# Two-layer transformer with persistent-memory attention, ternary feed-forward and grouped-query attention

A Trainium2 kernel in raw Bass, and a series of changes to it. Each change is traced through the code, then its result is given.

Each engine runs its own instruction stream, and semaphores alone order the streams. The tensor engine first fills six PSUM banks as a ring in the sequence of `ORDER`; `filled` announces a bank and `rel` hands it back. A loop of 12 steps then runs eight feed-forward tiles and, in banks 6 and 7, 13 shade units that transpose the remaining layer 1 weights and split them into an F32R high part and a remainder. The attention that follows takes 16 iterations over batch and key-value head, passing banks 6 and 7 by the counts of `full` and `free`. SBUF buffers sit at fixed offsets and many share bytes, so the same semaphores also decide when an address may change owner.

## The inputs

The reference program's inputs, by name, type and shape:

~~~text
L0_attn_seq: float32 [4, 256, 256]
L0_attn_w_norm: float32 [256]
L0_attn_w_qkv: float32 [256, 6144]
L0_attn_w_out: float32 [2048, 256]
L0_attn_pm: float32 [2, 32, 16, 64]
L0_ffn_weight: float32 [256, 256]
L0_ffn_bias: float32 [256]
L0_ffn_ln_gamma: float32 [256]
L0_ffn_ln_beta: float32 [256]
L1_attn_w_qkv: float32 [2560, 256]
L1_attn_w_o: float32 [256, 2048]
L1_ffn_w_fc: float32 [1024, 256]
L1_ffn_w_proj: float32 [256, 1024]
~~~

## The kernel

This version passes the check below. Parts that the changes do not touch are left out, as marked.

~~~python
from contextlib import ExitStack
import numpy as np
import concourse.bass as bass
from concourse import mybir
F32 = mybir.dt.float32
F32R = mybir.dt.float32r
BF16 = mybir.dt.bfloat16
ALU = mybir.AluOpType
ACT = mybir.ActivationFunctionType
AX = mybir.AxisListType
P = 128
B, SEQ, DIM = 4, 256, 256
KC = DIM // P
H, DH = 32, 64
HKV = 4
HG = H // HKV
HC = H * DH // P
QKV1 = (H + 2 * HKV) * DH
FF = 4 * DIM
THETA = 10000.0
EPS_LN, EPS_BIT = 1e-5, 1e-6
EPS_RMS = float(np.finfo(np.float32).eps)
MAGIC = 1.5 * 2.0 ** 23
MASKED = -1e30
WQ0_PIECES = 4
RING = 6
ITS = B * HKV
UNITS = 6
C_ID, C_MASK, C_EVEN, C_ONE, C_QC, C_QS, C_KC, C_KS = (P * i for i in range(8))
C_ALL = 8 * P
# ... lines 31 to 49 left out
ORDER = ([("wq0T", j) for j in range(HC // 2)] + [("yT0", b) for b in range(B)]
# ... lines 51 to 54 left out
RING_QKV = 5
assert len(ORDER) % RING == 0
UNIT = {key: n for n, key in enumerate(ORDER)}
RELEASES = {"yT0": "act", "ffn0T": "act", "wq0T": "act", "score0": "dve", "qkvT": "dve", "probT0": "act",
            "out0": "dve", "fcT": "act", "projT": "act", "yT1": "dve"}
HI = {u: sum(w in ("qkvT", "yT1") for w, _ in ORDER[:n + 1]) for u, n in UNIT.items()}
def released(engine, n):
    return sum(RELEASES[what] == engine for what, _ in ORDER[:n + 1])
def build(nc, seq, w_qkv0, w_out0, pm, w_ffn0, bias0, w_qkv1, w_o1, w_fc, w_proj, vec, const, out):
    with ExitStack() as ctx:
        def sb(name, shape, dt=F32):
            return ctx.enter_context(nc.sbuf_tensor(name, shape, dt))
        def sem(name):
            return ctx.enter_context(nc.semaphore(name))
        bank = [ctx.enter_context(nc.psum_tensor(f"bank{i}", [P, 512], F32)) for i in range(8)]
# ... lines 70 to 91 left out
        def at(name, offset, shape, dt=F32):
            ends[0] = max(ends[0], offset + 4 * int(np.prod(shape[1:])))
            return nc.alloc_sbuf_tensor_at(name, shape, dt, offset=base + offset)
        K = 1024
# ... lines 96 to 105 left out
        wout0 = at("wout0", 88 * K, [P, HC, DIM])
        wq0 = at("wq0", 104 * K, [P, KC, H * DH])
        y1 = at("y1", 104 * K, [P, B, 2, DIM])
        ffn_h = [at(f"ffn_h{t}", k * K, [P, FF]) for t, k in enumerate((104, 112, 108, 116, 120, 124, 128, 132))]
        kT = [at(f"kT{i}", 104 * K + 2 * K * i, [P, 2, SEQ], F32R) for i in range(2)]
        k_nat = at("k_nat", 108 * K, [P, 2, 2, 2, DH])
        rope_k = at("rope_k", 110 * K, [P, 2, 2, DH])
        v = [at(f"v{i}", 111 * K + K // 2 * i, [P, 2, DH]) for i in range(2)]
        oT = [at(f"oT_{w}", 112 * K + 4 * K * i, [P, 4, SEQ], F32R) for i, w in enumerate(("hi", "lo"))]
        nat_qkv = at("nat_qkv", 120 * K, [P, QKV1 // P, DIM])
        qT = [at(f"qT{i}", 120 * K + 8 * K * i, [P, HG, SEQ], F32R) for i in range(2)]
        xb = [at(f"xb_{w}", 136 * K + 2 * K * i, [P, 4, P], F32R) for i, w in enumerate(("hi", "lo"))]
        hT = [[at(f"hT{i}_{w}", 140 * K + 8 * K * i + 4 * K * j, [P, FF // P, P], F32R) for j, w in enumerate(("hi", "lo"))]
              for i in range(2)]
        prob = [at(f"prob{i}", 140 * K + 2 * K * i, [P, 512]) for i in range(3)]
        probT = [at(f"probT{i}", 146 * K + 2 * K * i, [P, 512]) for i in range(3)]
        o_n = at("o_n", 152 * K, [P, 2, 512])
        yT_full = at("yT_full", 156 * K, [P, B, 512])
        q_nat = at("q_nat", 156 * K, [P, 2, HG, 2, DH])
        nat_proj = at("nat_proj", 164 * K, [P, 2, FF])
        rope_a = at("rope_a", 164 * K, [P, 2, 512])
        rope_b = at("rope_b", 168 * K, [P, 2, 512])
        nat_fc = at("nat_fc", 180 * K, [P, FF // P, DIM])
        nat_o = at("nat_o", 172 * K, [P, 2, H * DH])
        nat_ffn0 = at("nat_ffn0", 172 * K, [P, 2, DIM])
        ffn0T = at("ffn0T", 174 * K, [P, KC, DIM], F32R)
        pmn = at("pmn", 176 * K, [H, 2, 2, 2, DH])
        wq0T = at("wq0T", 140 * K, [P, 4, 512])
        m0 = at("m0", 148 * K, [2 * H + 1, DIM])
        gT = at("gT", 149 * K, [2 * H, DIM])
        g0 = at("g0", 150 * K, [P, KC, 2 * H])
        blk_k = at("blk_k", 151 * K, [P, HC * 68])
        assert base + ends[0] <= nc.sbuf_usable_end
        ld = {n: sem("ld_" + n) for n in ("x", "cst", "vec", "bias", "pm", "ffn0", "wout", "qkv", "o", "fc", "proj", "rope")}
        ld_wq0 = [sem(f"ld_wq0_{i}") for i in range(WQ0_PIECES)]
        s_dve, s_pool = sem("s_dve"), sem("s_pool")
        filled = sem("filled")
        rel = {"act": sem("rel_act"), "dve": sem("rel_dve")}
        full_done, x_hi = sem("full_done"), sem("x_hi")
        hi_done = sem("hi_done")
        root_in, root_out = sem("root_in"), sem("root_out")
        const_done = sem("const_done")
        y0_done, y1_done = sem("y0_done"), sem("y1_done")
        sum_in, sum_out = sem("sum_in"), sem("sum_out")
        tern0, tern_fc, tern_proj = sem("tern0"), sem("tern_fc"), sem("tern_proj")
        lo0_done = sem("lo0_done")
        zeroed, pm_full, blk_done = sem("zeroed"), sem("pm_full"), sem("blk_done")
        gT_done, g_T = sem("gT_done"), sem("g_T")
        g_mm, g_done, m_full, m_done = sem("g_mm"), sem("g_done"), sem("m_full"), sem("m_done")
        e_in, e_out, prob0 = sem("e_in"), sem("e_out"), sem("prob0")
        f_fac, f_fc, f_gelu, f_norm, f_y, f_T, f_hi, f_lo, f_out, f_add = (
            sem("f_" + n) for n in ("fac", "fc", "gelu", "norm", "y", "T", "hi", "lo", "out", "add"))
        sh_full, sh_hi, sh_done = sem("sh_full"), sem("sh_hi"), sem("sh_done")
        xb_done = sem("xb_done")
        full = {6: sem("full6"), 7: sem("full7")}
        free = {6: sem("free6"), 7: sem("free7")}
        qn_done, kn_done = sem("qn_done"), sem("kn_done")
        s_full, s_max, s_exp, t_full, t_done, pv_done = (sem(n) for n in
                                                         ("s_full", "s_max", "s_exp", "t_full", "t_done", "pv_done"))
        rs_done, normed, oT_hi = sem("rs_done"), sem("normed"), sem("oT_hi")
        stored = sem("stored")
        block = ctx.enter_context(nc.Block())
        FILLS = {7: ["q0", "oT0", "qT0", "qT2", "qT3", "wo0"], 6: ["q1", "kv", "qT1", "oT1", "kT", "wo1"]}
        BEFORE, FIRST, INNER, LAST, AFTER = range(5)
        def place(what, it, kind):
            b = 7 if what in FILLS[7] else 6
            there = [w for w in FILLS[b] if (w[0:2] in ("oT", "wo") and kind in (INNER, LAST, AFTER))
                     or (w[0] in "qk" and kind in (BEFORE, FIRST, INNER))]
            before = {BEFORE: 0, FIRST: 4, LAST: (ITS - 1) * 6 + 2, AFTER: (ITS - 1) * 6 + 4}
            return b, (before[kind] if kind in before else it * 6 + 2) + there.index(what)
        def iterations(engine, iteration):
            iteration(0, 0, FIRST)
            with engine.Fori(1, ITS - 1, 2) as it:
                iteration(it, 1, INNER)
                iteration(it + 1, 0, INNER)
            iteration(ITS - 1, 1, LAST)
        def unit_heads(u):
            return (4, 4 * u, P) if u < 2 else (2, 2 * (u - 2), 2 * P)
        TILES = 8
        STEPS = TILES + 4
        SHADE = [("qkvT", j) for j in range(RING_QKV, QKV1 // 256)] + [("woT", j) for j in range(HC // 2)]
        SHADE_QKV = QKV1 // 256 - RING_QKV
        SHADE_STEPS = {0: (0, 1), 1: (2, 3), 2: (4, 5), 3: (6, 7), 4: (8, 9), 5: (10, 11), 6: (12,)}
        PROJECT_STEPS = {7: ("q0", "q1"), 8: ("kv",)}
        TURN_STEPS = {9: ("qT0", "qT1"), 10: ("qT2", "qT3"), 11: ("kT",)}
        def shade_places(n):
            what, j = SHADE[n]
            src = bank[6 + n % 2][:, :].rearrange("p (k n) -> p k n", k=2)
            if what == "qkvT":
                return [w[:, :, 256 * j:256 * j + 256] for w in qkvT], src
            return [w[:, 2 * j:2 * j + 2, :] for w in woT], src
        @block.sync
        def _(sp):
            sp.dma_start(cst[:, 0:C_QC], const[:, 0:C_QC]).then_inc(ld["cst"], 16)
            for w in range(2):
                for d in range(2):
                    sp.dma_start(pmn[:, w, :, d, :], pm[w, :, 0:2, :]).then_inc(ld["pm"], 16)
            wq0_cols = w_qkv0.rearrange("(c p) n -> p c n", p=P)
            piece = H * DH // WQ0_PIECES
            for i in range(WQ0_PIECES):
                sp.dma_start(wq0[:, :, piece * i:piece * i + piece],
                             wq0_cols[:, :, piece * i:piece * i + piece]).then_inc(ld_wq0[i], 16)
                if i == 0:
                    sp.dma_start(x[:, :, :, :], seq.rearrange("b (p e) d -> p b e d", e=2)).then_inc(ld["x"], 16)
            sp.dma_start(nat_ffn0[:, :, :], w_ffn0.rearrange("(c p) i -> p c i", p=P)).then_inc(ld["ffn0"], 16)
            sp.dma_start(nat_fc[:, :, :], w_fc.rearrange("(c p) n -> p c n", p=P)).then_inc(ld["fc"], 16)
            sp.dma_start(nat_proj[:, :, :], w_proj.rearrange("(c p) n -> p c n", p=P)).then_inc(ld["proj"], 16)
            sp.dma_start(wout0[:, :, :], w_out0.rearrange("(c p) n -> p c n", p=P)).then_inc(ld["wout"], 16)
            sp.dma_start(nat_qkv[:, :, :], w_qkv1.rearrange("(c p) n -> p c n", p=P)).then_inc(ld["qkv"], 16)
            sp.dma_start(cst[:, C_QC:C_ALL], const[:, C_QC:C_ALL]).then_inc(ld["rope"], 16)
            sp.wait_ge(filled, UNIT[("out0", B - 1)] + 1)
            sp.dma_start(nat_o[:, :, :], w_o1.rearrange("(c p) n -> p c n", p=P)).then_inc(ld["o"], 16)
            for b, w in ((7, "wo0"), (6, "wo1")):
                sp.wait_ge(free[b], place(w, ITS, AFTER)[1] + 1)
            sp.dma_start(out.rearrange("b (p e) d -> p b e d", e=2), x[:, :, :, :]).then_inc(stored, 16)
            sp.wait_ge(stored, 16)
        @block.scalar
        def _(act):
            act.dma_start(vecs[:, :, :], vec).then_inc(ld["vec"], 16)
            act.dma_start(m0[2 * H:2 * H + 1, :], bias0.rearrange("(a n) -> a n", a=1)).then_inc(ld["bias"], 16)
            def unit(what, j=0):
                n = UNIT[(what, j)]
                act.wait_ge(filled, n + 1)
                return bank[n % RING]
# ... lines 230 to 238 left out
            for j in range(HC // 2):
                ps = unit("wq0T", j)
                if j >= 4:
                    act.wait_ge(g_mm, j - 3)
                nc.scalar.activation(wq0T[:, j % 4, :], ps[:, :], ACT.Copy).then_inc(rel["act"], 1)
            act.wait_ge(ld["vec"], 16)
            for b in range(B):
# ... lines 246 to 258 left out
            def fc_T(j):
                ps = unit("fcT", j)
                nc.scalar.activation(fcT[:, :, 256 * j:256 * j + 256], ps[:, :].rearrange("p (k n) -> p k n", k=KC),
                                     ACT.Identity, bias=neg_magic[:, 0:1]).then_inc(rel["act"], 1)
            fc_T(0)
            fc_T(1)
            act.wait_ge(e_in, 1)
            nc.scalar.activation(small[:, 1, :], small[:, 0, :], ACT.Exp).then_inc(e_out, 1)
            def qkv_hi(j):
                ps = unit("qkvT", j)
                nc.scalar.activation(qkvT[0][:, :, 256 * j:256 * j + 256], ps[:, :].rearrange("p (k n) -> p k n", k=KC),
                                     ACT.Copy).then_inc(hi_done, 1)
            def y1_hi(b):
                ps = unit("yT1", b)[:, :].rearrange("p (k e t) -> p k t e", k=KC, e=2)
                for k in range(KC):
                    ins = nc.scalar.activation(xT[0][:, k, SEQ * b:SEQ * b + SEQ].rearrange("p (t e) -> p t e", e=2),
                                               ps[:, k, :, :], ACT.Copy)
                ins.then_inc(hi_done, 1)
            for what, j in ORDER[UNIT[("fcT", 2)]:UNIT[("yT1", 2)]]:
# ... lines 278 to 283 left out
                elif what == "probT0":
                    ps = unit("probT0")
                    nc.scalar.activation(probT0[0:2 * H, :], ps[0:2 * H, :], ACT.Copy).then_inc(rel["act"], 1)
                elif what == "qkvT":
                    qkv_hi(j)
                elif what == "yT1":
                    y1_hi(j)
            def hi_lo_T(what, it, kind, par):
                b, n = place(what, it, kind)
                act.wait_ge(full[b], n + 1)
                if what == "kT":
                    dst = kT[par][:, :, :]
                    src = bank[b][:, :].rearrange("p (s t) -> p s t", s=2)
                else:
                    j = int(what[2])
                    c, h = j // 2, 4 * (j % 2)
                    dst = qT[par][:, h:h + 4, P * c:P * c + P]
                    src = bank[b][:, :].rearrange("p (h t) -> p h t", h=4)
                nc.scalar.activation(dst, src, ACT.Copy).then_inc(free[b], 1)
            def gelu(t):
                act.wait_ge(f_fc, t + 1)
                for half in range(2):
                    ins = nc.scalar.activation(ffn_h[t][:, 512 * half:512 * half + 512],
                                               bank[2 * (t % 2) + half][:, :], ACT.Gelu, scale=ffac[:, t, 0:1])
                ins.then_inc(f_gelu, 1)
            def hidden_hi(t, half):
                if 0 <= t < TILES:
                    act.wait_ge(f_T, 2 * t + half + 1)
                    nc.scalar.activation(hT[t % 2][0][:, 4 * half:4 * half + 4, :],
                                         bank[4][:, :].rearrange("p (k n) -> p k n", k=4),
                                         ACT.Copy).then_inc(f_hi, 1)
            def hidden_y(t):
                act.wait_ge(f_norm, t + 1)
                nc.scalar.activation(ffn_h[t][:, :], ffn_h[t][:, :], ACT.Identity, bias=ffac[:, t, 4:5],
                                     scale=ffac[:, t, 3:4]).then_inc(f_y, 1)
            act.wait_ge(f_fac, 1)
            for step in range(STEPS):
                hidden_hi(step - 3, 0)
                if 0 <= step - 2 < TILES:
                    hidden_y(step - 2)
                hidden_hi(step - 3, 1)
                if step < TILES:
                    gelu(step)
                if step == 1:
                    y1_hi(2)
                    y1_hi(3)
                for n in SHADE_STEPS.get(step, ()):
                    act.wait_ge(sh_full, n + 1)
                    (hi, _), src = shade_places(n)
                    nc.scalar.activation(hi, src, ACT.Copy).then_inc(sh_hi, 1)
                for what in TURN_STEPS.get(step, ()):
                    hi_lo_T(what, -1, BEFORE, 0)
            def probs(it, u, par, kind):
                n = it * UNITS + u
                if u >= 3 or kind != FIRST:
                    act.wait_ge(t_full, n - 2)
                act.wait_ge(s_max, n + 1)
                heads, h, wide = unit_heads(u)
                h += 8 * (u >= 2)
                for j in range(heads):
                    ins = nc.scalar.activation(prob[u % 3][:, wide * j:wide * j + wide], bank[u % 2][:, wide * j:wide * j + wide],
                                               ACT.Exp, bias=neg_max[par][:, h + j:h + j + 1],
                                               accum_out=sums[par][:, h + j:h + j + 1])
                ins.then_inc(s_exp, 1)
            def probs_T(it, u, early=False):
                n = it * UNITS + u
                act.wait_ge(t_full, n + 1)
                if not early:
                    act.wait_ge(pv_done, n - 2)
                nc.scalar.activation(probT[u % 3][:, :], bank[2 + u % 2][:, :], ACT.Copy).then_inc(t_done, 1)
            def heads_T(c, it, kind):
                b, n = place(f"oT{c}", it, kind)
                act.wait_ge(full[b], n + 1)
                nc.scalar.activation(oT[0][:, :, P * c:P * c + P], bank[b][:, :].rearrange("p (c t) -> p c t", c=4),
                                     ACT.Copy).then_inc(oT_hi, 1)
            def iteration(it, par, kind):
                for u in range(UNITS):
# ... lines 361 to 384 left out
        def _(pool):
            pool.memset(blk_k[:, :], 0.0).then_inc(zeroed, 1)
            pool.memset(blk_v[:, :], 0.0).then_inc(zeroed, 1)
            pool.wait_ge(zeroed, 2)
            pool.memset(probT0[2 * H:2 * H + 1, :], 1.0).then_inc(zeroed, 1)
            pool.wait_ge(zeroed, 3)
            pool.memset(neg_half[:, :], -0.5).then_inc(zeroed, 1)
            pool.wait_ge(zeroed, 4)
            def root(a, n):
                pool.wait_ge(root_in, n)
                pool.tensor_tensor(a, a, neg_half[:, 0:a.shape[1], 0:a.shape[2]], ALU.pow).then_inc(root_out, 1)
            def own(ins, n):
                ins.then_inc(s_pool, 1)
                pool.wait_ge(s_pool, n)
            root(tok[:, 0:1, :], 1)
            root(tok[:, 4:5, :], 2)
            for b in range(B):
                root(tok[:, 0:2, 2 * b:2 * b + 2], b + 3)
            OWN = 3
            def sequence(it):
                for s in range(2):
                    ins = pool.tensor_copy(xb[s][:, :, :].rearrange("p (k c) t -> p k (c t)", k=KC),
                                           xT[s][:, :, bass.ds((it // HKV) * SEQ, SEQ)])
                ins.then_inc(xb_done, 1)
            def queries(it, kind, n):
                for c in range(2):
                    b, m = place(f"q{c}", it, kind)
                    pool.wait_ge(free[b], m + 1)
                    if c == 0 and kind != BEFORE:
                        if kind == FIRST:
                            pool.wait_ge(full[6], place("kT", -1, BEFORE)[1] + 1)
                            pool.wait_ge(full[7], place("qT3", -1, BEFORE)[1] + 1)
                        else:
                            pool.wait_ge(full[6], it * 6 + 2)
                            pool.wait_ge(full[7], it * 6 + 2)
                    hi, lo = (q_nat[:, c, :, s, :] for s in range(2))
                    terms = [a.rearrange("p (h d) -> p h d", h=HG) for a in (rope_a[:, c, :], rope_b[:, c, :])]
                    pool.tensor_tensor(hi.bitcast(F32R), *terms, ALU.add)
                    own(pool.tensor_tensor(terms[0], *terms, ALU.add), n + c + 1)
                    pool.tensor_tensor(lo, terms[0], hi, ALU.subtract).then_inc(qn_done, 1)
            def keys(it, kind, n):
                b, m = place("kv", it, kind)
                pool.wait_ge(free[b], m + 1)
                k1, k2 = rope_k[:, 0, :, :], rope_k[:, 1, :, :]
                for w in range(2):
                    pool.tensor_tensor(k_nat[:, 0, :, w, :].bitcast(F32R), k1, k2, ALU.add)
                own(pool.tensor_tensor(k1, k1, k2, ALU.add), n + 3)
                for w in range(2):
                    ins = pool.tensor_tensor(k_nat[:, 1, :, w, :], k1, k_nat[:, 0, :, w, :], ALU.subtract)
                ins.then_inc(kn_done, 1)
            def prepare(it, kind, n, more):
                queries(it, kind, n)
                keys(it, kind, n)
                if more:
                    sequence(it + 2)
            for step in range(TILES + 1):
                if step >= 1:
                    root(ffac[:, step - 1:step, 1:2], step + B + 2)
                if step == 4:
                    pool.wait_ge(sh_done, SHADE_QKV)
                    pool.wait_ge(rel["dve"], released("dve", UNIT[("yT1", 0)]))
                    sequence(0)
            prepare(-1, BEFORE, 0, True)
            prepare(0, FIRST, OWN, True)
            with pool.Fori(1, ITS - 2) as it:
                prepare(it, INNER, OWN * (it + 1), True)
            prepare(ITS - 2, INNER, OWN * (ITS - 1), False)
        @block.vector
        def _(dve):
            count = [0]
            def link(ins):
                count[0] += 1
                ins.then_inc(s_dve, 1)
                dve.wait_ge(s_dve, count[0])
            def ask(dst, src, eps):
                dve.tensor_scalar(dst, src, eps, None, ALU.add).then_inc(root_in, 1)
            def unit(what, j=0):
                n = UNIT[(what, j)]
                dve.wait_ge(filled, n + 1)
                return bank[n % RING]
            def layer_stats(tiles):
                for t in tiles:
                    ins = dve.bn_stats(stats[:, t, :], x[:, t // 2, t % 2, :])
                link(ins)
                for t in tiles:
                    ins = dve.bn_aggr(mv[:, t, :], stats[:, t, :])
                link(ins)
# ... lines 472 to 480 left out
            layer_stats(range(8))
            dve.tensor_scalar(rc, var, 1.0 + EPS_LN, EPS_LN * EPS_LN, ALU.mult, ALU.add).then_inc(root_in, 1)
            link(dve.tensor_scalar(ms, var, EPS_LN, None, ALU.add))
            link(dve.reciprocal(ms, ms))
# ... lines 485 to 487 left out
            link(dve.tensor_scalar(ms, ms, EPS_RMS, None, ALU.add))
            dve.tensor_tensor(f1, ms, c, ALU.mult).then_inc(root_in, 1)
            for n, (name, w) in enumerate((("ffn0", nat_ffn0), ("fc", nat_fc))):
                dve.wait_ge(ld[name], 16)
# ... lines 492 to 498 left out
            def ternary(w, inverse):
                link(dve.tensor_scalar(w, w, inverse, 1.0, ALU.mult, ALU.min))
                return dve.tensor_scalar(w, w, -1.0, MAGIC, ALU.max, ALU.add)
            dve.wait_ge(g_mm, HC // 2)
            dve.tensor_copy(gT[:, :], bank[6][0:2 * H, 0:DIM]).then_inc(gT_done, 1)
            dve.wait_ge(ld["proj"], 16)
            dve.tensor_reduce(wsum[:, 2:3], nat_proj[:, :, :], AX.XY, ALU.add, apply_absolute_value=True).then_inc(sum_in, 1)
            dve.wait_ge(sum_out, 1)
            dve.tensor_scalar(winv[:, 0:1], bank[7][:, 0:1], 1.0 / (DIM * DIM), 1e-5, ALU.mult, ALU.add)
# ... lines 508 to 513 left out
            for b in range(B):
                dve.wait_ge(full_done, b + 1)
                at = slice(SEQ * b, SEQ * b + SEQ)
                whole = yT_full[:, b, :].rearrange("p (k t) -> p k t", k=KC)
                dve.tensor_copy(xT[0][:, :, at], whole).then_inc(x_hi, 1)
                dve.wait_ge(x_hi, b + 1)
                dve.tensor_tensor(xT[1][:, :, at], whole, xT[0][:, :, at].bitcast(F32), ALU.subtract).then_inc(lo0_done, 1)
            ternary(nat_fc[:, :, :], winv[:, 1:2]).then_inc(tern_fc, 1)
            dve.wait_ge(m_full, 1)
            dve.tensor_copy(m0[0:2 * H, :], bank[6][0:2 * H, 0:DIM]).then_inc(m_done, 1)
            ps = unit("score0")
            dve.wait_ge(root_out, 2)
            for b in range(B):
                at = slice(2 * H * b, 2 * H * b + 2 * H)
                ins = dve.tensor_scalar(small[:, 3, at], ps[:, at], f1[:, 2 * b + 1:2 * b + 2], DH ** -0.5, ALU.mult, ALU.mult)
            ins.then_inc(rel["dve"], 1)
            dve.wait_ge(rel["dve"], released("dve", UNIT[("score0", 0)]))
            pair = small[:, :, :].rearrange("p w (n j) -> p w n j", j=2)
            top = small[:, 2, 0:H * B]
            link(dve.tensor_tensor(top, pair[:, 3, :, 0], pair[:, 3, :, 1], ALU.max))
            for j in range(2):
                ins = dve.tensor_tensor(pair[:, 0, :, j], pair[:, 3, :, j], top, ALU.subtract)
            ins.then_inc(e_in, 1)
            dve.wait_ge(e_out, 1)
            link(dve.tensor_tensor(top, pair[:, 1, :, 0], pair[:, 1, :, 1], ALU.add))
            link(dve.reciprocal(top, top))
            for j in range(2):
                ins = dve.tensor_tensor(pair[:, 3, :, j], pair[:, 1, :, j], top, ALU.mult)
            ins.then_inc(prob0, 1)
            ternary(nat_proj[:, :, :], winv[:, 2:3]).then_inc(tern_proj, 1)
            def qkv_lo(j):
                ps = unit("qkvT", j)
                at = slice(256 * j, 256 * j + 256)
                dve.wait_ge(hi_done, HI[("qkvT", j)])
                dve.tensor_tensor(qkvT[1][:, :, at], ps[:, :].rearrange("p (k n) -> p k n", k=KC),
                                  qkvT[0][:, :, at].bitcast(F32), ALU.subtract).then_inc(rel["dve"], 1)
            def y1_lo(b):
                ps = unit("yT1", b)[:, :].rearrange("p (k e t) -> p k t e", k=KC, e=2)
                dve.wait_ge(hi_done, HI[("yT1", b)])
                for k in range(KC):
                    at = slice(SEQ * b, SEQ * b + SEQ)
                    ins = dve.tensor_tensor(xT[1][:, k, at].rearrange("p (t e) -> p t e", e=2), ps[:, k, :, :],
                                            xT[0][:, k, at].bitcast(F32).rearrange("p (t e) -> p t e", e=2), ALU.subtract)
                ins.then_inc(rel["dve"], 1)
            def norm1(b):
                dve.wait_ge(root_out, b + 3)
                for t in (2 * b, 2 * b + 1):
                    ins = dve.tensor_scalar(y1[:, b, t % 2, :], x[:, b, t % 2, :], mean[:, t:t + 1], r[:, t:t + 1],
                                            ALU.subtract, ALU.mult)
                ins.then_inc(y1_done, 1)
# ... lines 564 to 585 left out
            link(dve.tensor_tensor(c, c, f1, ALU.mult))
            dve.tensor_scalar(ffac[:, :, 0], c, wscale[:, 1:2], None, ALU.mult).then_inc(f_fac, 1)
            def hidden_stats(t):
                dve.wait_ge(f_gelu, t + 1)
                dve.bn_stats(fstat[:, t, 0:6], ffn_h[t][:, 0:512])
                link(dve.bn_stats(fstat[:, t, 6:12], ffn_h[t][:, 512:1024]))
                link(dve.bn_aggr(fmv[:, t, :], fstat[:, t, :]))
                fm, fv = fmv[:, t, 0:1], fmv[:, t, 1:2]
                ask(ffac[:, t, 1:2], fv, EPS_BIT)
                link(dve.reciprocal(ffac[:, t, 2:3], fv))
                link(dve.tensor_tensor(ffac[:, t, 2:3], ffac[:, t, 2:3], fv, ALU.mult))
            def hidden_factors(t):
                dve.wait_ge(root_out, t + B + 3)
                link(dve.tensor_scalar(ffac[:, t, 3:4], ffac[:, t, 1:2], ffac[:, t, 2:3], wscale[:, 2:3], ALU.mult, ALU.mult))
                dve.tensor_scalar(ffac[:, t, 4:5], ffac[:, t, 3:4], fmv[:, t, 0:1], -1.0, ALU.mult, ALU.mult).then_inc(f_norm, 1)
            def hidden_lo(t, half):
                dve.wait_ge(f_hi, 2 * t + half + 1)
                dve.tensor_tensor(hT[t % 2][1][:, 4 * half:4 * half + 4, :], bank[4][:, :].rearrange("p (k n) -> p k n", k=4),
                                  hT[t % 2][0][:, 4 * half:4 * half + 4, :].bitcast(F32), ALU.subtract).then_inc(f_lo, 1)
            def ffn_add(t):
                dve.wait_ge(f_out, t + 1)
                dve.tensor_tensor(x[:, t // 2, t % 2, :], x[:, t // 2, t % 2, :], bank[5][:, 0:DIM],
                                  ALU.add).then_inc(f_add, 1)
# ... lines 609 to 623 left out
            def rope_kv(it, kind, par):
# ... lines 625 to 632 left out
                for s in range(2):
                    d = DH // 2
                    dve.tensor_tensor(rope_k[:, 1, :, d * s:d * s + d], kv[:, :, 0, d * (1 - s):d * (1 - s) + d],
                                      sin[:, :, s, :], ALU.mult)
                dve.tensor_copy(v[par][:, :, :], kv[:, :, 1, :]).then_inc(free[b], 1)
            for step in range(STEPS):
                t = step - 3
                if step == 1:
                    y1_lo(2)
                    y1_lo(3)
                if 0 <= t < TILES:
                    hidden_lo(t, 0)
                if 1 <= step <= TILES:
                    hidden_stats(step - 1)
                if 0 <= t < TILES:
                    hidden_lo(t, 1)
                if 1 <= step <= TILES:
                    hidden_factors(step - 1)
                if t >= 1:
                    ffn_add(t - 1)
                for n in SHADE_STEPS.get(step, ()):
                    dve.wait_ge(sh_hi, n + 1)
                    (hi, lo), src = shade_places(n)
                    dve.tensor_tensor(lo, src, hi.bitcast(F32), ALU.subtract).then_inc(sh_done, 1)
                if step == min(PROJECT_STEPS):
                    dve.wait_ge(ld["rope"], 16)
                for what in PROJECT_STEPS.get(step, ()):
                    if what == "kv":
                        rope_kv(-1, BEFORE, 0)
                    else:
                        rope_q(int(what[1]), -1, BEFORE)
            def maxima(it, u, par):
                dve.wait_ge(s_full, it * UNITS + u + 1)
                heads, h, _ = unit_heads(u)
                h += 8 * (u >= 2)
                dve.tensor_reduce(neg_max[par][:, h:h + heads], bank[u % 2][:, :].rearrange("p (h k) -> p h k", h=heads),
                                  AX.X, ALU.max, negate=True).then_inc(s_max, 1)
            def normalise(it, c, par):
                dve.wait_ge(pv_done, it * UNITS + (2 if c == 0 else 6))
                dve.reciprocal(rsum[par][:, 8 * c:8 * c + 8], sums[par][:, 8 * c:8 * c + 8]).then_inc(rs_done, 1)
                dve.wait_ge(rs_done, it * 2 + c + 1)
                dve.tensor_tensor(o_n[:, c, :].rearrange("p (h d) -> p h d", h=HG),
                                  bank[4 + c][:, :].rearrange("p (h d) -> p h d", h=HG),
                                  rsum[par][:, 8 * c:8 * c + 8].rearrange("p (h a) -> p h a", a=1).to_broadcast([P, HG, DH]),
                                  ALU.mult).then_inc(normed, 1)
            def heads_lo(c, it, kind):
                b, n = place(f"oT{c}", it, kind)
                dve.wait_ge(oT_hi, it * 2 - 1 + c)
                dst = slice(P * c, P * c + P)
                dve.tensor_tensor(oT[1][:, :, dst], bank[b][:, :].rearrange("p (c t) -> p c t", c=4),
                                  oT[0][:, :, dst].bitcast(F32), ALU.subtract).then_inc(free[b], 1)
            def add_out(e, it, kind):
                b, n = place(f"wo{e}", it, kind)
                dve.wait_ge(full[b], n + 1)
                dst = x[:, bass.ds((it - 1) // HKV, 1), e, :]
                dve.tensor_tensor(dst, dst, bank[b][:, 0:DIM].rearrange("p (a n) -> p a n", a=1), ALU.add).then_inc(free[b], 1)
            def iteration(it, par, kind):
                maxima(it, 0, par)
# ... lines 691 to 718 left out
        def _(pe):
            def ring(what, j=0):
                n = UNIT[(what, j)]
                if n >= RING:
                    engine = RELEASES[ORDER[n - RING][0]]
                    pe.wait_ge(rel[engine], released(engine, n - RING))
                return bank[n % RING]
            def transposes(ps, blocks):
                for j, a in enumerate(blocks):
                    ins = pe.transpose(ps[:, P * j:P * j + P], a, ident)
                return ins
# ... lines 730 to 737 left out
            def g_products(j):
                pe.wait_ge(rel["act"], released("act", UNIT[("wq0T", j)]))
                for c in (2 * j, 2 * j + 1):
                    ins = pe.matmul(bank[6][0:2 * H, 0:DIM], blk_k[:, 64 * c:64 * c + 64], wq0T[:, j % 4, DIM * (c % 2):DIM * (c % 2) + DIM],
                                    start=c == 0, stop=c == HC - 1)
                ins.then_inc(g_mm, 1)
# ... lines 744 to 761 left out
            pe.wait_ge(sum_in, 1)
            pe.matmul(bank[7][:, 0:3], ones, wsum[:, 0:3], start=True, stop=True).then_inc(sum_out, 1)
            pe.wait_ge(ld["wout"], 16)
            for c in range(HC):
# ... lines 766 to 779 left out
            def qkv_T(j):
                ps = ring("qkvT", j)
                transposes(ps, [nat_qkv[:, c, P * k:P * k + P] for k in range(KC) for c in (2 * j, 2 * j + 1)]).then_inc(filled, 1)
# ... lines 783 to 812 left out
            def y1_T(b):
                ps = ring("yT1", b)
                pe.wait_ge(y1_done, b + 1)
                transposes(ps, [y1[:, b, e, P * k:P * k + P] for k in range(KC) for e in range(2)]).then_inc(filled, 1)
# ... lines 817 to 824 left out
            def fc(t):
                if t >= 2:
                    pe.wait_ge(f_gelu, t - 1)
                col = SEQ * (t // 2) + t % 2
                for half in range(2):
                    n = 0
                    for k in range(KC):
                        for s in range(2):
                            ins = pe.matmul(bank[2 * (t % 2) + half][:, :], xT[s][:, k, col:col + 2 * P - 1:2],
                                            fcT[:, k, 512 * half:512 * half + 512], start=n == 0, stop=n == 3)
                            n += 1
                ins.then_inc(f_fc, 1)
            def hidden_T(t, half):
                pe.wait_ge(f_y, t + 1)
                if t or half:
                    pe.wait_ge(f_lo, 2 * t + half)
                transposes(bank[4], [ffn_h[t][:, P * k:P * k + P] for k in range(4 * half, 4 * half + 4)]).then_inc(f_T, 1)
            def proj(t):
                pe.wait_ge(f_lo, 2 * t + 2)
                if t >= 1:
                    pe.wait_ge(f_add, t)
                n = 0
                for k in range(FF // P):
                    for s in range(2):
                        ins = pe.matmul(bank[5][:, 0:DIM], hT[t % 2][s][:, k, :], projT[:, k, :],
                                        start=n == 0, stop=n == 2 * FF // P - 1)
                        n += 1
                ins.then_inc(f_out, 1)
            def shade_T(n):
                if n >= 2:
                    pe.wait_ge(sh_done, n - 1)
                what, j = SHADE[n]
                if what == "qkvT":
                    blocks = [nat_qkv[:, c, P * k:P * k + P] for k in range(KC) for c in (2 * j, 2 * j + 1)]
                else:
                    pe.wait_ge(ld["o"], 16)
                    blocks = [nat_o[:, k, P * c:P * c + P] for c in (2 * j, 2 * j + 1) for k in range(2)]
                transposes(bank[6 + n % 2], blocks).then_inc(sh_full, 1)
            W = [(0, 0), (1, 0), (0, 1)]
            def group_cols(w, k, it, what):
                g = (it + 1) % HKV
                if what == "q":
                    return w[:, k, bass.ds(g * (HG * DH), HG * DH)]
                kv = w[:, k, H * DH:QKV1].rearrange("p (w n) -> p w n", w=2)
                return kv[:, :, bass.ds(g * DH, DH)]
            def project_q(c, it, kind):
                b, n = place(f"q{c}", it, kind)
                if n > 0 or kind == INNER:
                    pe.wait_ge(free[b], n)
                if c == 0:
                    pe.wait_ge(xb_done, it + 2)
                i = 0
                for s, w in W:
                    for k in range(KC):
                        ins = pe.matmul(bank[b][:, :], xb[s][:, 2 * k + c, :], group_cols(qkvT[w], k, it, "q"), start=i == 0, stop=i == 5)
                        i += 1
                ins.then_inc(full[b], 1)
            def project_kv(it, kind):
                b, n = place("kv", it, kind)
                pe.wait_ge(free[b], n)
                for c in range(2):
                    i = 0
                    for s, w in W:
                        for k in range(KC):
                            ins = pe.matmul(bank[b][:, P * c:P * c + P].rearrange("p (w d) -> p w d", w=2), xb[s][:, 2 * k + c, :],
                                            group_cols(qkvT[w], k, it, "kv"), start=i == 0, stop=i == 5)
                            i += 1
                ins.then_inc(full[b], 1)
            def turn(what, it, kind):
# ... lines 894 to 903 left out
                transposes(bank[b], blocks).then_inc(full[b], 1)
            pe.wait_ge(rel["act"], released("act", len(ORDER) - 1))
            pe.wait_ge(rel["dve"], released("dve", UNIT[("yT1", 1)]))
            for step in range(STEPS):
                t = step - 3
                if t == 0:
                    pe.wait_ge(rel["dve"], released("dve", len(ORDER) - 1))
                if 0 <= t < TILES:
                    hidden_T(t, 0)
# ... lines 913 to 923 left out
                for what in PROJECT_STEPS.get(step, ()):
                    if what == "kv":
                        project_kv(-1, BEFORE)
                    else:
                        pe.wait_ge(sh_done, len(SHADE))
                        project_q(int(what[1]), -1, BEFORE)
                for what in TURN_STEPS.get(step, ()):
                    turn(what, -1, BEFORE)
            def scores(it, u, par, kind):
                if u == 0:
                    for b in (6, 7):
                        pe.wait_ge(free[b], 4 if kind == FIRST else it * 6 + 1)
                if u >= 2 or kind != FIRST:
                    pe.wait_ge(s_exp, it * UNITS + u - 1)
# ... lines 938 to 947 left out
                pe.matmul(diag, ident_b[:, :], mask_b[:, 0:heads, :], start=False, stop=True,
                          skip_group_check=True).then_inc(s_full, 1)
            def prob_T(it, u, early=False):
                n = it * UNITS + u
                pe.wait_ge(s_exp, n + 1)
                if not early:
                    pe.wait_ge(t_done, n - 1)
                transposes(bank[2 + u % 2], [prob[u % 3][:, P * j:P * j + P] for j in range(4)]).then_inc(t_full, 1)
            def heads_out(it, u, par, first=False):
                n = it * UNITS + u
                pe.wait_ge(t_done, n + 1)
                if first:
                    pe.wait_ge(f_add, TILES)
                elif u in (0, 2):
                    pe.wait_ge(normed, it * 2 - (1 if u == 0 else 0))
                heads, h, _ = unit_heads(u)
                for j in range(heads):
# ... lines 965 to 972 left out
            def turn_heads(c, it, kind):
                b, n = place(f"oT{c}", it, kind)
                pe.wait_ge(free[b], n)
                pe.wait_ge(normed, it * 2 - 1 + c)
                transposes(bank[b], [o_n[:, c, P * j:P * j + P] for j in range(4)]).then_inc(full[b], 1)
# ... lines 978 to 1041 left out
_INS = ["L0_attn_seq", "L0_attn_w_qkv", "L0_attn_w_out", "L0_attn_pm", "L0_ffn_weight", "L0_ffn_bias",
        "L1_attn_w_qkv", "L1_attn_w_o", "L1_ffn_w_fc", "L1_ffn_w_proj"]
_VECS = ["L0_ffn_ln_gamma", "L0_ffn_ln_beta", "L0_attn_w_norm"]
def kernel(**inputs):
# ... lines 1046 to 1049 left out
    for name in _INS:
        a = np.ascontiguousarray(inputs[name])
        arrays[f"in_{name}_dram"] = a
        args.append(nc.dram_tensor(f"in_{name}_dram", a.shape, mybir.dt.from_np(a.dtype), kind="ExternalInput").ap())
    arrays["vec_dram"] = np.ascontiguousarray(np.stack([np.asarray(inputs[n]).reshape(KC, P) for n in _VECS]).transpose(2, 0, 1))
    args.append(nc.dram_tensor("vec_dram", (P, len(_VECS), KC), F32, kind="ExternalInput").ap())
    arrays["const_dram"] = constants()
    args.append(nc.dram_tensor("const_dram", (P, C_ALL), F32, kind="ExternalInput").ap())
    args.append(nc.dram_tensor("out_0_dram", (B, SEQ, DIM), F32, kind="ExternalOutput").ap())
# ... lines 1059 to 1062 left out
~~~

## The check

Each version is built for the chip and then run in the instruction-level simulator with its race detector on. The run must end, and the outputs must be finite and agree with the reference within bounds. A version can fail by a data race (a PSUM bank conflict among them), a semaphore race, a deadlock, NaN or inf, wrong values, a read of memory that it has not written, or a refusal by the build. The simulator fills memory that was never written with NaN and refuses most reads of bytes that still belong to an earlier tile.

## Change 1, to the kernel above

~~~diff
--- before.py
+++ after.py
@@ -121,6 +121,7 @@
         probT = [at(f"probT{i}", 146 * K + 2 * K * i, [P, 512]) for i in range(3)]
         o_n = at("o_n", 152 * K, [P, 2, 512])
         yT_full = at("yT_full", 156 * K, [P, B, 512])
+        stage = [at(f"stage{i}", (156 + 2 * i) * K, [P, 512]) for i in range(2)]
         q_nat = at("q_nat", 156 * K, [P, 2, HG, 2, DH])
         nat_proj = at("nat_proj", 164 * K, [P, 2, FF])
         rope_a = at("rope_a", 164 * K, [P, 2, 512])
@@ -155,7 +156,7 @@
         e_in, e_out, prob0 = sem("e_in"), sem("e_out"), sem("prob0")
         f_fac, f_fc, f_gelu, f_norm, f_y, f_T, f_hi, f_lo, f_out, f_add = (
             sem("f_" + n) for n in ("fac", "fc", "gelu", "norm", "y", "T", "hi", "lo", "out", "add"))
-        sh_full, sh_hi, sh_done = sem("sh_full"), sem("sh_hi"), sem("sh_done")
+        sh_full, sh_out, sh_done = sem("sh_full"), sem("sh_out"), sem("sh_done")
         xb_done = sem("xb_done")
         full = {6: sem("full6"), 7: sem("full7")}
         free = {6: sem("free6"), 7: sem("free7")}
@@ -190,10 +191,7 @@
         TURN_STEPS = {9: ("qT0", "qT1"), 10: ("qT2", "qT3"), 11: ("kT",)}
         def shade_places(n):
             what, j = SHADE[n]
-            src = bank[6 + n % 2][:, :].rearrange("p (k n) -> p k n", k=2)
-            if what == "qkvT":
-                return [w[:, :, 256 * j:256 * j + 256] for w in qkvT], src
-            return [w[:, 2 * j:2 * j + 2, :] for w in woT], src
+            return [w[:, :, 256 * j:256 * j + 256] for w in qkvT] if what == "qkvT" else [w[:, 2 * j:2 * j + 2, :] for w in woT]
         @block.sync
         def _(sp):
             sp.dma_start(cst[:, 0:C_QC], const[:, 0:C_QC]).then_inc(ld["cst"], 16)
@@ -329,8 +327,9 @@
                     y1_hi(3)
                 for n in SHADE_STEPS.get(step, ()):
                     act.wait_ge(sh_full, n + 1)
-                    (hi, _), src = shade_places(n)
-                    nc.scalar.activation(hi, src, ACT.Copy).then_inc(sh_hi, 1)
+                    if n >= 2:
+                        act.wait_ge(sh_done, n - 1)
+                    nc.scalar.activation(stage[n % 2][:, :], bank[6 + n % 2][:, :], ACT.Copy).then_inc(sh_out, 1)
                 for what in TURN_STEPS.get(step, ()):
                     hi_lo_T(what, -1, BEFORE, 0)
             def probs(it, u, par, kind):
@@ -400,7 +399,7 @@
             root(tok[:, 4:5, :], 2)
             for b in range(B):
                 root(tok[:, 0:2, 2 * b:2 * b + 2], b + 3)
-            OWN = 3
+            OWN0, OWN = len(SHADE), 3
             def sequence(it):
                 for s in range(2):
                     ins = pool.tensor_copy(xb[s][:, :, :].rearrange("p (k c) t -> p k (c t)", k=KC),
@@ -438,17 +437,21 @@
                 if more:
                     sequence(it + 2)
             for step in range(TILES + 1):
+                for n in SHADE_STEPS.get(step, ()):
+                    pool.wait_ge(sh_out, n + 1)
+                    (hi, lo), src = shade_places(n), stage[n % 2][:, :].rearrange("p (k n) -> p k n", k=2)
+                    own(pool.tensor_copy(hi, src), n + 1)
+                    pool.tensor_tensor(lo, src, hi.bitcast(F32), ALU.subtract).then_inc(sh_done, 1)
                 if step >= 1:
                     root(ffac[:, step - 1:step, 1:2], step + B + 2)
                 if step == 4:
-                    pool.wait_ge(sh_done, SHADE_QKV)
                     pool.wait_ge(rel["dve"], released("dve", UNIT[("yT1", 0)]))
                     sequence(0)
-            prepare(-1, BEFORE, 0, True)
-            prepare(0, FIRST, OWN, True)
+            prepare(-1, BEFORE, OWN0, True)
+            prepare(0, FIRST, OWN0 + OWN, True)
             with pool.Fori(1, ITS - 2) as it:
-                prepare(it, INNER, OWN * (it + 1), True)
-            prepare(ITS - 2, INNER, OWN * (ITS - 1), False)
+                prepare(it, INNER, OWN0 + OWN * (it + 1), True)
+            prepare(ITS - 2, INNER, OWN0 + OWN * (ITS - 1), False)
         @block.vector
         def _(dve):
             count = [0]
@@ -650,10 +653,6 @@
                     hidden_factors(step - 1)
                 if t >= 1:
                     ffn_add(t - 1)
-                for n in SHADE_STEPS.get(step, ()):
-                    dve.wait_ge(sh_hi, n + 1)
-                    (hi, lo), src = shade_places(n)
-                    dve.tensor_tensor(lo, src, hi.bitcast(F32), ALU.subtract).then_inc(sh_done, 1)
                 if step == min(PROJECT_STEPS):
                     dve.wait_ge(ld["rope"], 16)
                 for what in PROJECT_STEPS.get(step, ()):
~~~

The shade units' split moves: the scalar engine copies each bank into `stage`, and Pool then writes hi and lo, with `own` counts offset by `OWN0`. Two things are to be checked: whether `sequence(0)` writes `xb` only after the transposes of `nat_qkv` at those addresses have finished, and whether `stage` shares its bytes with `yT_full` and `q_nat` only at times when neither is live.

`xb` holds 136K to 140K, and `nat_qkv` holds 120K to 140K as 20 blocks of 1K, so `xb` lies on blocks 16 to 19. Units `("qkvT", 8)` and `("qkvT", 9)` transpose those blocks; they are shade units 3 and 4. `sh_full` rises on a unit's last transpose, the scalar copy waits for it, and Pool waits with `pool.wait_ge(sh_out, n + 1)`. At step 4 Pool handles shade units 8 and 9 first, so `sh_out` is at least 10 before `sequence(0)` and those transposes are over.

`stage` spans 156K to 160K, which is batches 0 and 1 of `yT_full`. VectorE reads them ahead of the instruction that raises `f_fac`; its queue is strict FIFO (the Trainium skill, "PSUM — Partial Sum Buffer"), and its wait on `x_hi` for batch 2 is for an instruction behind those reads. The scalar engine passes `act.wait_ge(f_fac, 1)` before its first copy.

Pool writes `q_nat` after its step loop, having waited for `sh_out` 13 and then, in `queries`, for `free[7]`, whose first rise follows `project_q` and its `pe.wait_ge(sh_done, len(SHADE))`, so Pool's own reads of `stage` are over too. Reuse of `stage` waits for `sh_done` at `n - 1`, and `own` counts 1 to 13, then from 14.

Verdict: it passes the check.

Result: the version passed the check.

## Change 2, to the kernel above

~~~diff
--- before.py
+++ after.py
@@ -400,7 +400,7 @@
             root(tok[:, 4:5, :], 2)
             for b in range(B):
                 root(tok[:, 0:2, 2 * b:2 * b + 2], b + 3)
-            OWN = 3
+            OWN0, OWN = len(SHADE), 3
             def sequence(it):
                 for s in range(2):
                     ins = pool.tensor_copy(xb[s][:, :, :].rearrange("p (k c) t -> p k (c t)", k=KC),
@@ -525,7 +525,7 @@
             dve.wait_ge(root_out, 2)
             for b in range(B):
                 at = slice(2 * H * b, 2 * H * b + 2 * H)
-                ins = dve.tensor_scalar(small[:, 3, at], ps[:, at], f1[:, 2 * b + 1:2 * b + 2], DH ** -0.5, ALU.mult, ALU.mult)
+                ins = dve.tensor_scalar(small[:, 3, at], ps[:, at], f1[:, 2 * b + 1:2 * b + 2], None, ALU.mult)
             ins.then_inc(rel["dve"], 1)
             dve.wait_ge(rel["dve"], released("dve", UNIT[("score0", 0)]))
             pair = small[:, :, :].rearrange("p w (n j) -> p w n j", j=2)
~~~

The change defines `OWN0` beside `OWN` in the Pool block, and replaces the second scalar `DH ** -0.5` and its multiply with `None` where `score0` is scaled into `small`. Two things are to be checked: whether `OWN` keeps the value that the `own` waits on `s_pool` count by, and whether the scores in `small[:, 3, :]` carry the full scale that the softmax needs.

`OWN0, OWN = len(SHADE), 3` binds `OWN0` to 13 and `OWN` to 3. One `prepare` issues three `own` instructions, two in `queries` at `n + c + 1` and one in `keys` at `n + 3`. The calls still pass 0, `OWN`, `OWN * (it + 1)` and `OWN * (ITS - 1)`, and Pool has no shade work in this version. The counts on `s_pool` are therefore unchanged, and this place holds.

The `score0` line used to multiply each score by the token factor in `f1` and by `DH ** -0.5`, which is 1/8 for `DH` of 64. With `None` there, `small[:, 3, :]` holds scores eight times as large. What follows takes the pair's maximum into `top`, subtracts it, and runs `nc.scalar.activation(small[:, 1, :], small[:, 0, :], ACT.Exp)`, which has no `scale` argument.

The subtraction keeps the factor of eight, so where the two scaled scores were d apart, the lower one's exponent is now -8d. The normalised pair is then far too sharp, the layer 0 attention mixes its values with wrong weights, and the error goes on into `x` and the output.

Verdict: it gives wrong values.

Result: the version gave wrong values.

~~~text
output 0 (4, 256, 256): relative error 5.474e-02 (under 2e-2 is asked for); farthest at (1, 165, 233): 40.398414611816406 for 32.36024856567383
~~~

## Change 3, on top of change 1

~~~diff
--- before.py
+++ after.py
@@ -851,7 +851,7 @@
                 ins.then_inc(f_out, 1)
             def shade_T(n):
                 if n >= 2:
-                    pe.wait_ge(sh_done, n - 1)
+                    pe.wait_ge(sh_out, n - 1)
                 what, j = SHADE[n]
                 if what == "qkvT":
                     blocks = [nat_qkv[:, c, P * k:P * k + P] for k in range(KC) for c in (2 * j, 2 * j + 1)]
~~~

In `shade_T` the tensor engine's wait before reusing a bank moves from `sh_done` to `sh_out`, with the same count. Two things are to be checked: whether `sh_out` at `n - 1` means that every read of `bank[6 + n % 2]` for unit `n - 2` has finished, and whether `stage[n % 2]` is still rewritten only after Pool has read unit `n - 2` from it.

For unit `n - 2` the scalar engine copies the whole of `bank[6 + n % 2]` into `stage[n % 2]`, and that copy itself carries `.then_inc(sh_out, 1)`. Pool takes both hi and lo from `stage`, in SBUF, so this copy is the unit's one read of the bank. The scalar queue is strict FIFO with one increment per unit, so `sh_out` at `n - 1` counts units 0 to `n - 2` as complete. When `shade_T(n)` writes the bank, its reader has finished; the copy of unit `n - 1` reads the other bank.

`stage[n % 2]` is rewritten by the scalar copy of unit `n`, not by the tensor engine. That copy still stands behind `act.wait_ge(sh_done, n - 1)`. `sh_done` rises on Pool's subtraction, the second and last read of `stage` for a unit, and the hi copy before it is covered by `own`. A tensor engine that runs one unit ahead fills a bank but cannot reach `stage`.

The finished weights are guarded separately: `project_q` in the step loop follows `pe.wait_ge(sh_done, len(SHADE))`, all 13 units.

Verdict: it passes the check.

Result: the version passed the check.

## Change 4, on top of change 3

~~~diff
--- before.py
+++ after.py
@@ -445,13 +445,14 @@
                 if step >= 1:
                     root(ffac[:, step - 1:step, 1:2], step + B + 2)
                 if step == 4:
+                    pool.wait_ge(sh_done, SHADE_QKV)
                     pool.wait_ge(rel["dve"], released("dve", UNIT[("yT1", 0)]))
                     sequence(0)
-            prepare(-1, BEFORE, OWN0, True)
-            prepare(0, FIRST, OWN0 + OWN, True)
+            prepare(-1, BEFORE, 0, True)
+            prepare(0, FIRST, OWN, True)
             with pool.Fori(1, ITS - 2) as it:
-                prepare(it, INNER, OWN0 + OWN * (it + 1), True)
-            prepare(ITS - 2, INNER, OWN0 + OWN * (ITS - 1), False)
+                prepare(it, INNER, OWN * (it + 1), True)
+            prepare(ITS - 2, INNER, OWN * (ITS - 1), False)
         @block.vector
         def _(dve):
             count = [0]
~~~

The change adds a Pool wait on `sh_done` before `sequence(0)` and removes `OWN0` from the counts passed to `prepare`. Two things are to be checked: whether Pool, which itself raises `sh_done`, has issued at least `SHADE_QKV` of those increments before that wait, and whether each `own` wait in `queries` and `keys` names the `s_pool` value reached only when its own instruction completes.

`SHADE_QKV` is 10 - 5, which is 5. Pool raises `sh_done` once per shade unit, and at step 4 the shade loop stands ahead of `if step == 4:`. Steps 0 to 4 hold two units each, so ten increments have been issued when Pool meets the wait for 5. The wait depends on nothing behind it in Pool's queue, and this place holds.

The shade loop still runs `own(pool.tensor_copy(hi, src), n + 1)` for 13 units and waits for each, so `s_pool` is 13 when the step loop ends. `prepare(-1, BEFORE, 0, True)` enters `queries` with `n` of 0. At `c` of 0 the add into `terms[0]`, which is `rope_a[:, 0, :]`, brings `s_pool` to 14 on completion, yet its wait is for 1 and passes at once.

The following subtraction reads `terms[0]` with no wait that covers the add's write. The Trainium skill's "GPSIMD Engine Reference" says that completion does not hold back the next Pool instruction. The waits in `keys` and in every later `prepare` are short by the same 13, but this read of `rope_a` comes first.

Verdict: it fails with a data race.

Result: the version failed with a data race.

~~~text
RaceCondition: Single-core race (core 0)
READ(rope_a_102) without proper synchronization with prior op WRITE(rope_a_102) which is Pool instruction #53, but this READ is only synchronized with Pool instructions through #50.
Prior Instruction I-735 :  PL TensorTensor out=[dt.float32@rope_a_102_set:[[1024, 128], [1, 512]]] in=[dt.float32@rope_a_102_set:[[1024, 128], [1, 512]], dt.float32@rope_b_103_set:[[1024, 128], [1, 512]]] op=AluOpType.add  update:S[s_pool]++1
Current Instruction I-737 :  PL TensorTensor wait:S[s_pool]>=1 out=[dt.float32@q_nat_100_set+64:[[2048, 128], [128, 8], [1, 64]]] in=[dt.float32@rope_a_102_set:[[1024, 128], [1, 512]], dt.float32@q_nat_100_set:[[2048, 128], [128, 8], [1, 64]]] op=AluOpType.subtract  update:S[qn_done]++1
~~~
